# A change to a kernel

A Trainium2 kernel in raw Bass. Each change is traced through the code before it is run; then its result is given, and at the end why.

## The inputs

The reference program's inputs, by name, type and shape:

~~~text
x: float32 [16, 64, 512]
ctx_1024: float32 [16, 1601, 512]
L0_xattn_Wq: float32 [512, 512]
L0_xattn_bq: float32 [512]
L0_xattn_Wkv: float32 [512, 1024]
L0_xattn_bkv: float32 [1024]
L0_xattn_Wout: float32 [512, 512]
L0_xattn_bout: float32 [512]
L0_attn_Wq: float32 [512, 512]
L0_attn_Wk: float32 [512, 512]
L0_attn_Wv: float32 [512, 512]
L0_attn_Wo: float32 [512, 512]
L0_ffn_w1: float32 [8, 2048, 512]
L0_ffn_w2: float32 [8, 512, 1024]
L0_ffn_router_w: float32 [8, 512]
~~~

## The kernel

This version passes the check below. Parts that the changes do not touch are left out, as marked.

~~~python
from contextlib import ExitStack
import concourse.bass as bass
from concourse import mybir
F32 = mybir.dt.float32
F32R = mybir.dt.float32r
U32 = mybir.dt.uint32
I32 = mybir.dt.int32
ALU = mybir.AluOpType
ACT = mybir.ActivationFunctionType
AX = mybir.AxisListType
P = 128
B, LQ, D = 16, 64, 512
LC = 1601
H, HD = 16, 32
# ... lines 15 to 17 left out
NT = B * LQ
TT = NT // P
# ... lines 20 to 24 left out
CHUNKS = 6
CHUNK_W = [CW] * (CHUNKS - 1) + [LC2 - CW * (CHUNKS - 1)]
CHUNK_MAX = CHUNK_W[-1]
TAIL = LC - (JT - 1) * P
E, INTER = 8, 1024
# ... lines 30 to 40 stand in the diff
REGION = REGION_BLOCKS * BLOCK
ZERO_PIECES = -(-(E * REGION + BLOCK) // (ZERO_ROWS * (B - 1)))
# ... lines 43 to 70 left out
def positive(value):
    return not isinstance(value, int) or value > 0
def build(nc, x, ctx, wq, bq, wk, wv, bk, bv, wout, bout, lwq, lwk, lwv, lwo, router, w1, w2, out):
# ... lines 74 to 77 left out
    rows_out = nc.dram_tensor("rows_out", (SLOTS * BLOCK, D), F32, kind="Internal").ap()
# ... lines 79 to 84 left out
def cross_attention(nc, ident, x, ctx, wq, bq, wk, wv, bk, bv, q_parts, attn_t, inv_t, rows_in, rows_out):
    with ExitStack() as mem:
        def sb(name, shape, dt=F32):
            return mem.enter_context(nc.sbuf_tensor(name, shape, dt))
# ... lines 89 to 200 left out
        def _(sp):
# ... lines 202 to 209 left out
            def store_o(b):
                for s in range(2):
                    for e in range(2):
                        row = 2 * HD * s + HD * e
                        to = attn_t.rearrange("(g p) n -> p g n", p=P)[row:row + HD, :, bass.ds(b * LQ, LQ)]
                        sp.dma_start(to, o_t[row:row + HD, :, LQ * e:LQ * e + LQ]).then_inc(o_stored, 16)
            def load_q(b, half):
                for part in range(2):
                    for e in range(2):
                        for copy in range(2):
                            src = q_parts[part].rearrange("(n e r) t -> e r n t", e=2, r=HD)[
                                e, :, 4 * half:4 * half + 4, bass.ds(b * LQ, LQ)]
                            row = 2 * HD * copy + HD * e
                            sp.dma_start(q_blocks[half][row:row + HD, :, part, LQ * e:LQ * e + LQ].bitcast(F32), src
                                         ).then_inc(q_loaded[half], 16)
            def spread_inv(b, par):
                sp.wait_ge(inv_done, PAIRS * (b + 1))
                one = inv_t[bass.ds(b, 1)]
# ... lines 228 to 230 left out
                for s in range(2):
                    for e in range(2):
                        row = 2 * HD * s + HD * e
                        src = one.rearrange("a (g s) e q -> s e (a g) q", s=2)[s, e]
                        sp.dma_start(inv_rows[row:row + HD, :, :], src.unsqueeze(0).to_broadcast([HD, DT, LQ])
# ... lines 236 to 242 stand in the diff
                for p in range(PAIRS):
                    if p == 1 and positive(b):
                        sp.wait_ge(o_final, b)
                        store_o(b - 1)
                    if kv:
                        for k in range(pieces * p // PAIRS, pieces * (p + 1) // PAIRS):
                            sp.dma_start(rows_flat[bass.ds(b * pieces + k, 1)].rearrange("a p c -> (a p) c"), zeros[:]
# ... lines 250 to 295 left out
        def _(pool):
            def split_ctx(b, c, ks):
# ... lines 298 to 302 left out
                nc.gpsimd.tensor_tensor(ctx_lo[c % 2][:, 0:w], ctx_raw[c % 2][:, 0:w],
                                        ctx_hi[c % 2][:, 0:w].bitcast(F32), ALU.subtract).then_inc(ctx_lo_done, 1)
# ... lines 305 to 313 left out
            def batch(b, par, kv):
                chunks = CHUNKS * (b + 1) + (2 if isinstance(b, int) and b == 0 else 1)
                for p in range(PAIRS):
# ... lines 317 to 321 left out
                    nc.gpsimd.tensor_tensor(v_parts[:, :, 1, :], v[par][:, :, 64 * p:64 * p + 64],
                                            v_parts[:, :, 0, :].bitcast(F32), ALU.subtract).then_inc(v_lo_done, 1)
# ... lines 324 to 331 left out
            nc.gpsimd.affine_select(out=ident[:], in_=ident[:], compare_op=ALU.not_equal, fill=1.0, base=0,
                                    pattern=[[-1, P]], channel_multiplier=1).then_inc(ident_made, 1)
# ... lines 334 to 347 left out
        def _(dve):
            def split_ctx(b, c):
# ... lines 350 to 352 left out
                if positive(n - 1):
                    before, at = (b, c - 2) if c >= 2 else (b - 1, c - 2 + CHUNKS)
                    lasts = START_LAST_OF_CHUNK if isinstance(before, int) and before == 0 else LAST_OF_CHUNK
                    dve.wait_ge(kv_done, NU * before + lasts[at] + 1)
# ... lines 357 to 367 left out
            def outputs(n, p):
# ... lines 369 to 373 left out
                nc.vector.tensor_tensor(o_mid[:], ps_o[0:64, 0], o_low[:], ALU.add).then_inc(o_step, 1)
                dve.wait_ge(o_step, 2 * n + 2)
                nc.vector.tensor_tensor(o_t[64 * s:64 * s + 64, g, :], ps_o[0:64, 1], o_mid[:], ALU.add).then_inc(o_done, 1)
            def divide(batches):
# ... lines 378 to 381 left out
                nc.vector.tensor_tensor(both, both, rows_inv, ALU.mult).then_inc(o_scaled, 1)
# ... lines 383 to 385 left out
            def guard(n, p):
                q = p % 2
                dve.wait_ge(scores_done, n + 1)
                nc.vector.tensor_reduce(row_max[:, q:q + 1], ps_s[:, S0:S0 + LC], AX.X, ALU.max).then_inc(max_done, 1)
# ... lines 390 to 397 left out
            def rest(n, g, kv):
                m, k, j = rows(TG[g][0]), len(TG[g]), TG[g][0]
                dve.wait_ge(pt_hi_done, n * NG + g + 1)
                nc.vector.tensor_tensor(probs_t[0:m, j:j + k, 1, :], ps_turned[kv][g][0:m, 0:k, :],
                                        probs_t[0:m, j:j + k, 0, :].bitcast(F32), ALU.subtract).then_inc(pt_lo_done, 1)
# ... lines 403 to 431 left out
            def rest_of_values():
                dve.wait_ge(w_hi_done, DT + 1)
                nc.vector.tensor_tensor(wv_lo[:], wv_raw, wv_hi[:].bitcast(F32), ALU.subtract).then_inc(w_lo_done, 1)
            def norm_x():
# ... lines 436 to 441 left out
                nc.vector.tensor_scalar(std[:], mean_var[:, :, 1], LN_EPS, None, ALU.add).then_inc(var_done, 1)
# ... lines 443 to 445 left out
                for t in range(TT):
                    nc.vector.tensor_scalar(xs[:, t, :], xs[:, t, :], mean_var[:, t, 0:1], rstd[:, t:t + 1],
                                            ALU.subtract, ALU.mult).then_inc(xn_done, 1)
            def rest_of_query(n):
# ... lines 450 to 452 left out
                nc.vector.scalar_tensor_tensor(
                    out=q_lo[n % 2], in0=ps_s[:, n % 4 * BANK:(n % 4 + 1) * BANK], scalar=bq_sb[:, n // 2:n // 2 + 1],
                    in1=q_hi[n % 2].bitcast(F32), op0=ALU.add, op1=ALU.subtract).then_inc(q_lo_done, 1)
# ... lines 456 to 458 left out
            nc.vector.tensor_tensor(ctx_lo[0][:, 0:DT * CHUNK_W[0]], ctx_raw[0][:, 0:DT * CHUNK_W[0]],
                                    ctx_hi[0][:, 0:DT * CHUNK_W[0]].bitcast(F32), ALU.subtract).then_inc(ctx_lo_done, 1)
# ... lines 461 to 484 left out
        def _(act):
            def copy_unit(b, par, n):
# ... lines 487 to 496 left out
                else:
                    m = rows(which)
                    nc.scalar.copy(v[par][0:m, which, :], ps_kv[bank][0:m, :]).then_inc(kv_copied, 1)
# ... lines 500 to 678 left out
class Tail:
    def __init__(self, nc, mem):
        def sb(name, shape, dt=F32):
            return mem.enter_context(nc.sbuf_tensor(name, shape, dt))
# ... lines 683 to 687 left out
        def room(name, *tensors):
            at = nc.sbuf_base
            at = -(-at // 32) * 32
# ... lines 691 to 719 left out
        self.at = placed
# ... lines 721 to 731 left out
def finish_rows(nc, eng, m, r, then, sems):
# ... lines 733 to 735 left out
    nc.vector.tensor_scalar(m.xn[:, r, :], m.x2[:, r, :], m.mean_var[:, r, 0:1], m.rstd[:, r:r + 1],
                            ALU.subtract, ALU.mult).then_inc(xn_done, 1)
def start_rows(nc, eng, m, t, source_ready, then, sems):
# ... lines 739 to 742 left out
    nc.vector.tensor_scalar(m.std[:, t:t + 1], m.mean_var[:, t, 1:2], LN_EPS, None, ALU.add).then_inc(var_done, 1)
SPLIT = ("lwq", "lwk", "lwv")
def output_projection(nc, ident, m, x, attn_t, wout, bout, lwq, lwk, lwv, lwo, router):
    with ExitStack() as stage:
# ... lines 747 to 782 left out
        def _(act):
            for t in range(TT + 1):
# ... lines 785 to 791 left out
                if t < len(SPLIT):
                    act.wait_ge(w_loaded[SPLIT[t]], 16)
                    nc.scalar.copy(m.at[SPLIT[t] + "_hi"][:], w_raw[SPLIT[t]]).then_inc(w_hi_done, 1)
        @block.gpsimd
        def _(pool):
            for i, name in enumerate(SPLIT):
                pool.wait_ge(w_hi_done, i + 1)
                nc.gpsimd.tensor_tensor(m.at[name + "_lo"][:], w_raw[name], m.at[name + "_hi"][:].bitcast(F32),
                                        ALU.subtract).then_inc(w_lo_done, 1)
        @block.vector
        def _(dve):
            steps = [0]
            def then(ins):
                steps[0] += 1
                ins.then_inc(step, 1)
                dve.wait_ge(step, steps[0])
            def add_bias(t):
                dve.wait_ge(x_loaded[t // 2], 16)
                nc.vector.tensor_tensor(xs[:, t, :], xs[:, t, :], m.bout_sb[:], ALU.add).then_inc(x_biased, 1)
            def ready(t):
# ... lines 812 to 815 left out
                nc.vector.tensor_tensor(m.x2[:, t, :], ps[t % 2][:], xs[:, t, :], ALU.add).then_inc(x_added, 1)
# ... lines 817 to 851 left out
def attend_route_and_experts(nc, ident, m, rows_in, rows_out, w1, w2, out):
    with ExitStack() as mem:
        def sb(name, shape, dt=F32):
            return mem.enter_context(nc.sbuf_tensor(name, shape, dt))
# ... lines 856 to 871 left out
        lane = sb("lane", [P, E])
        triangle = sb("triangle", [P, P])
        all_ones = sb("all_ones", [P, P])
        before = sb("before", [P, P], F32R)
# ... lines 876 to 882 stand in the diff
        top_at = sb("top_at", [P, TT, 8], U32)
# ... lines 884 to 887 left out
        at = sb("at", [P, TT, 2, E])
# ... lines 889 to 906 stand in the diff
        swapped = sb("swapped", [P, TT])
# ... lines 908 to 913 left out
        counts = sb("counts", [P, E])
        rows = m.at["rows"]
        rows_hi, rows_lo, silu, y, w2_raw = ([m.at[f"{n}{i}"] for i in range(2)]
                                             for n in ("rows_hi", "rows_lo", "silu", "y", "w2_raw"))
        RAW = 4
        AHEAD = 2
# ... lines 920 to 922 left out
        w2_hi, w2_lo, y_hi, y_lo, down = (m.at[n] for n in ("w2_hi", "w2_lo", "y_hi", "y_lo", "down"))
        taken = xn
        stored_mark = sb("stored_mark", [P, 2])
        ps_pair = [mem.enter_context(nc.psum_tensor(f"ps_pair{i}", [P, 2, BANK], F32)) for i in range(2)]
        ps_one = [mem.enter_context(nc.psum_tensor(f"ps_one{i}", [P, BANK], F32)) for i in range(4)]
        ps_kv, ps_heads = ps_pair
        ps_v, ps_ks, ps_proj, ps_turn = ps_one
        ps_up, ps_d = ps_pair, ps_one[0:RB]
# ... lines 931 to 946 left out
        pool_consts, rank_consts = sem("pool_consts"), sem("rank_consts")
        routed, logits_read, chosen_done = sem("routed"), sem("logits_read"), sem("chosen")
        counted, ranked, ranks_read, placed = sem("counted"), sem("ranked"), sem("ranks_read"), sem("placed")
        totalled, step, tables_done, lifted_done, exp_done = (
# ... lines 951 to 957 left out
        rows_turned, rows_hi_done, rows_lo_done = sem("rows_turned"), sem("rows_hi"), sem("rows_lo")
        up_done, silu_done, y_done, y_hi_done, y_lo_done = sem("up"), sem("silu"), sem("y"), sem("y_hi"), sem("y_lo")
        parts_done, down_free, down_stored = sem("down_parts"), sem("down_free"), sem("down_stored")
# ... lines 961 to 966 left out
        def mapped_to(n):
            if n < TT:
# ... lines 969 to 1006 stand in the diff
                    sp.dma_start(w1_raw[u % RAW][:], w1[bass.ds(e, 1), u].rearrange(
                        "a p (t s c) -> (a p) t s c", t=DT, s=2)).then_inc(w1_loaded[u % RAW], 16)
                    if u % WC == WC - 1:
                        c = u // WC
                        k = NW2 * s + c
                        if positive(k - 1):
                            sp.wait_ge(w2_lo_done, k - 1)
                        sp.dma_start(w2_raw[c % 2][:], w2[bass.ds(e, 1), c].rearrange(
                            "a p (k n) -> (a p) k n", k=WC)).then_inc(w2_loaded[c % 2], 16)
            sp.wait_ge(made, NF)
            sp.wait_ge(mapped, NF)
            over_slots(sp, slot)
# ... lines 1019 to 1021 left out
                sp.dma_start(ov[:, t, :], x2[:, t, :]).then_inc(stored, 16)
# ... lines 1023 to 1044 stand in the diff
                    nc.gpsimd.indirect_dma_start(
                        out=rows_in, out_offset=bass.IndirectOffsetOnAxis(ap=place[:, r, j:j + 1], axis=0),
                        in_=xn[:, r, :], in_offset=None).then_inc(dispatched, 16)
            last = over_slots(pool, slot)
            pool.wait_ge(combine_ready, 1)
            pool.wait_ge(dispatched, 16 * 2 * TT)
            for k in range(2):
                pool.wait_ge(down_stored, 16 * (last + k))
                nc.gpsimd.tensor_tensor(stored_mark[:, k:k + 1], ident[:, 0:1], ident[:, 1:2], ALU.subtract
# ... lines 1054 to 1063 left out
        def _(act):
            def split_w1(s, u):
                n = IT * s + u
                act.wait_ge(w1_loaded[u % RAW], 16 * (s * (IT // RAW) + u // RAW + 1))
                if positive(n - RAW + 1):
                    act.wait_ge(up_done, n - RAW + 1)
                nc.scalar.copy(w1_hi[u % RAW][:], w1_raw[u % RAW][:]).then_inc(w1_hi_done, 1)
            def split_w2(s, c):
                act.wait_ge(w2_loaded[c % 2], 16 * (s * (NW2 // 2) + c // 2 + 1))
# ... lines 1073 to 1101 stand in the diff
                        split_w1(s + 1, u + AHEAD - IT)
                    if u == 0 and not first:
                        split_w2(s - 1, NW2 - 1)
# ... lines 1105 to 1119 stand in the diff
                    act.wait_ge(mapped, n - 1)
                nc.scalar.activation(expo[n % 2][:], low[n % 2][:], ACT.Exp).then_inc(expo_done, 1)
            act.wait_ge(zero_done, 5)
            for t in range(STEPS):
# ... lines 1124 to 1132 left out
                if 0 <= r < TT:
# ... lines 1134 to 1136 left out
                    nc.scalar.copy(att_t[r % 2][:], ps_r).then_inc(att_copied, 1)
# ... lines 1138 to 1140 left out
                    nc.scalar.activation(m.std[:, r:r + 1], m.std[:, r:r + 1], ACT.Sqrt).then_inc(norm_sems[1], 1)
                r = t - TURN
# ... lines 1143 to 1159 stand in the diff
            def then(ins):
                steps[0] += 1
                ins.then_inc(step, 1)
                dve.wait_ge(step, steps[0])
            def split_w1(s, u):
# ... lines 1165 to 1211 stand in the diff
                then(nc.vector.tensor_tensor(swapped[:], out_f[:, :, 0], out_f[:, :, 1], ALU.is_gt))
                then(nc.vector.tensor_tensor(kept[:], out_f[:, :, 0], out_f[:, :, 1], ALU.is_lt))
            def combine_weights():
                dve.wait_ge(exp_done, 1)
                then(nc.vector.tensor_reduce(total[:], lifted[:, :, 0:E], AX.X, ALU.add))
                then(nc.vector.reciprocal(total[:], total[:]))
                then(nc.vector.tensor_tensor(share[:], lifted[:, :, E:E + 2], total[:].unsqueeze(2).to_broadcast([P, TT, 2]),
                                             ALU.mult))
                for j in range(2):
# ... lines 1221 to 1238 stand in the diff
            for i in range(2):
                nc.vector.memset(v_two[i], 0.0).then_inc(zero_done, 1)
# ... lines 1241 to 1249 left out
            for n in range(NF + 1):
# ... lines 1251 to 1255 left out
                if n >= 1:
                    r = n - 1
# ... lines 1258 to 1264 stand in the diff
            def ready(t):
                dve.wait_ge(proj_done, t + 1)
                nc.vector.tensor_tensor(x2[:, t, :], ps_proj[:], x2[:, t, :], ALU.add).then_inc(x_added, 1)
                dve.wait_ge(x_added, t + 1)
            def choose(r):
# ... lines 1270 to 1277 left out
                nc.vector.tensor_tensor(chosen[:, r, :], picked[:, r, 0], picked[:, r, 1], ALU.add).then_inc(chosen_done, 1)
                dve.wait_ge(chosen_done, r + 1)
                dve.wait_ge(counted, r + 1)
                nc.vector.tensor_tensor(taken_before[:, r + 1, :], taken_before[:, r, :].bitcast(F32),
                                        chosen[:, r, :].bitcast(F32), ALU.add).then_inc(counted, 1)
            def assign(r):
# ... lines 1284 to 1288 left out
                nc.vector.tensor_copy(place[:, r, :], place_f[:, r, :]).then_inc(placed, 1)
            dve.wait_ge(consts_done, 1)
            for t in range(STEPS):
# ... lines 1292 to 1296 left out
                if 0 <= r < TT:
# ... lines 1298 to 1304 left out
                    nc.vector.tensor_tensor(
                        kv_blocks[r % 2][:, :, :, P:].rearrange("p g b c -> p (g b) c"),
                        head_of[:].unsqueeze(1).to_broadcast([P, 2 * DT, DT]),
                        KEY_SUMS.unsqueeze(2).to_broadcast([P, 2 * DT, DT]), ALU.mult).then_inc(blocks_done, 1)
                r = t - HEADS
                if 0 <= r < TT:
# ... lines 1311 to 1315 left out
                    for i in range(2):
                        last = nc.vector.tensor_tensor(
                            att[r % 2][:, i * 2 * P:(i + 1) * 2 * P].rearrange("p (g h c) -> p g h c", g=2, h=DT),
                            heads[:, i, :, 0:P].rearrange("p g (h c) -> p g h c", h=DT),
                            den[r % 2][:, i].unsqueeze(3).to_broadcast([P, 2, DT, HD]), ALU.mult)
# ... lines 1321 to 1324 left out
                if 0 <= r < TT:
                    start_rows(nc, dve, m, r, ready, then, norm_sems)
# ... lines 1327 to 1345 stand in the diff
                    dve.wait_ge(taken_done[t], 16 * (k + 1))
                    if n:
                        dve.wait_ge(weighed, n)
                    nc.vector.scalar_tensor_tensor(out=x2[:, t, :], in0=taken[:, t, :], scalar=weight[:, t, k:k + 1],
                                                   in1=x2[:, t, :], op0=ALU.mult, op1=ALU.add).then_inc(weighed, 1)
        @block.tensor
        def _(pe):
            def product(to, still, moving):
                for k in range(DT):
                    for i, (a, b) in enumerate(((0, 0), (0, 1), (1, 0))):
                        last = nc.tensor.matmul(to, still[a][:, k, :], moving[b][:, k, :],
                                                start=(k == 0 and i == 0), stop=(k == DT - 1 and i == 2))
                return last
            def turn_rows(s, r):
                if r == 0:
                    pe.wait_ge(rows_loaded, 16 * (s + 1))
                if positive(RB * s + r) and not is_first(s):
                    pe.wait_ge(rows_lo_done, RB * s + r)
# ... lines 1364 to 1370 stand in the diff
                    pe.wait_ge(rows_lo_done, RB * (s + 1))
                if positive(n - 1):
                    pe.wait_ge(y_done, n - 1)
                for side in range(2):
# ... lines 1375 to 1389 stand in the diff
                                                stop=(k == IT - 1 and i == 2))
                last.then_inc(parts_done, 1)
# ... lines 1392 to 1401 left out
            def rank(t):
# ... lines 1403 to 1406 left out
                pe.wait_ge(logits_read, r + 1)
                pe.wait_ge(chosen_done, r + 1)
# ... lines 1409 to 1421 stand in the diff
                if n >= 4:
# ... lines 1423 to 1512 left out
            for r in range(RB):
# ... lines 1514 to 1520 stand in the diff
    import numpy as np
# ... lines 1522 to 1547 left out
    args.append(nc.dram_tensor(_OUT, (NT, D), F32, kind="ExternalOutput").ap())
# ... lines 1549 to 1552 left out
~~~

## The check

Each version is built for the chip and then run in the instruction-level simulator with its race detector on. The run must end, and the outputs must be finite and agree with the reference within bounds. A version can fail by a data race, a semaphore race, a deadlock, NaN or inf, wrong values, a read of memory that it has not written, or a refusal by the build. The simulator fills memory that was never written with NaN and refuses most reads of bytes that still belong to an earlier tile.

## Change 1, to the kernel above

~~~diff
--- before.py
+++ after.py
@@ -30,11 +30,12 @@
 IT = INTER // P
 BANK = 512
 BLOCK = 384
-SLOTS = (2 * NT + E * (BLOCK - 1)) // BLOCK
-SLOTS += SLOTS % 2
 RB = BLOCK // P
-SLOTS_MIN = -(-2 * NT // BLOCK)
-PAIRS_MAX, PAIRS_MIN = (SLOTS - 2) // 2, (SLOTS_MIN - 1) // 2
+WIDTH = [min(BLOCK, -(-(2 * NT // (k + 1)) // 2) * 2) for k in range(E)]
+LAST_RB = -(-WIDTH[-1] // P)
+PAIRS_MAX = (2 * NT // (BLOCK + 1) + 1) // 2
+EXTRA = 2 * PAIRS_MAX + 1
+SLOTS = E + 2 * PAIRS_MAX
 ZERO_W = 256
 ZERO_ROWS = P * ZERO_W // D
 REGION_BLOCKS = -(-NT // BLOCK)
@@ -236,7 +237,7 @@
                                      ).then_inc(inv_loaded, 16)
             def batch(b, par, kv):
                 if not kv:
-                    tail = rows_out[(2 * PAIRS_MIN + 2) * BLOCK:, :].rearrange("(p r) d -> p (r d)", p=P)
+                    tail = rows_out[E * BLOCK:, :].rearrange("(p r) d -> p (r d)", p=P)
                     w = zeros.shape[1]
                     sp.dma_start(tail.rearrange("p (r c) -> p r c", c=w),
                                  zeros[:].unsqueeze(1).to_broadcast([P, tail.shape[1] // w, w])).then_inc(tail_zeroed, 16)
@@ -876,7 +877,20 @@
         ones = sb("ones", [P, P], F32R)
         region_base = sb("region_base", [P, E])
         limit = sb("limit", [P, E, REGION_BLOCKS])
-        slot_no = sb("slot_no", [P, SLOTS + 1])
+        slot_no = sb("slot_no", [P, E])
+        rank_of = sb("rank_of", [P, E])
+        key = sb("key", [P, E])
+        pairwise = sb("pairwise", [P, E, E])
+        sorted_f = sb("sorted_f", [P, E])
+        is_last = sb("is_last", [P, EXTRA])
+        to_last = sb("to_last", [P, EXTRA])
+        overflow_at = sb("overflow_at", [P, E])
+        overflow_by = sb("overflow_by", [P, E])
+        main_at = sb("main_at", [P, E])
+        at_main = sb("at_main", [P, TT, 2])
+        at_over = sb("at_over", [P, TT, 2])
+        at_limit = sb("at_limit", [P, TT, 2])
+        last_row = sb("last_row", [P, 1])
         pair_from = sb("pair_from", [P, PAIRS_MAX])
         logits = sb("logits", [P, TT, E])
         top = sb("top", [P, TT, 8])
@@ -889,18 +903,18 @@
         place_f = sb("place_f", [P, TT, 2])
         place = sb("place", [P, TT, 2], U32)
         blocks = sb("blocks", [P, E])
-        over = sb("over", [P, E, REGION_BLOCKS])
+        over = sb("over", [P, E, REGION_BLOCKS - 1])
         up_to = sb("up_to", [P, E, E])
         end = sb("end", [P, E])
         first = sb("first", [P, E])
-        past = sb("past", [P, SLOTS + 1, E - 1])
+        past = sb("past", [P, EXTRA, E - 1])
         skip = sb("skip", [P, E - 1])
-        slot_f = sb("slot_f", [P, SLOTS + 1])
-        row_f = sb("row_f", [P, SLOTS + 1])
+        slot_f = sb("slot_f", [P, E - 1 + EXTRA])
+        row_f = sb("row_f", [P, E - 1 + EXTRA])
         pair_f = sb("pair_f", [P, PAIRS_MAX])
         pairs_f = sb("pairs_f", [P, 1])
-        slot_expert = sb("slot_expert", [1, SLOTS + 1], I32)
-        slot_row = sb("slot_row", [1, SLOTS + 1], I32)
+        slot_expert = sb("slot_expert", [1, E - 1 + EXTRA], I32)
+        slot_row = sb("slot_row", [1, E - 1 + EXTRA], I32)
         slot_pairs = sb("slot_pairs", [1, 1], I32)
         out_f = sb("out_f", [P, TT, 2])
         out_place = sb("out_place", [P, 2, TT], U32)
@@ -969,38 +983,37 @@
                 return q_t[:, n // 2, (n % 2) * BANK:(n % 2 + 1) * BANK]
             return k_f[:, n - TT, :]
         def over_slots(engine, slot):
-            slot(0, 0, False)
+            for k in range(E - 1):
+                slot(k, k % 2, False, WIDTH[k])
             engine.wait_ge(tables_done, 3)
-            pairs = engine.value_load(slot_pairs[0:1, 0:1], min_val=PAIRS_MIN, max_val=PAIRS_MAX)
+            pairs = engine.value_load(slot_pairs[0:1, 0:1], min_val=0, max_val=PAIRS_MAX)
             with engine.Fori(0, PAIRS_MAX) as i:
                 with engine.If(i < pairs):
-                    slot(i * 2 + 1, 1, False)
-                    slot(i * 2 + 2, 0, False)
-            slot(pairs * 2 + 1, 1, True)
-            return pairs * 2 + 1
+                    slot(i * 2 + E - 1, 1, False, BLOCK)
+                    slot(i * 2 + E, 0, False, BLOCK)
+            slot(pairs * 2 + E - 1, 1, True, WIDTH[E - 1])
+            return pairs * 2 + E - 1
         def is_first(s):
             return isinstance(s, int) and s == 0
         @block.sync
         def _(sp):
             def load_rows(s):
-                if is_first(s):
-                    row = 0
-                else:
+                if positive(s):
                     sp.wait_ge(rows_turned, s * RB)
-                    row = sp.value_load(slot_row[0:1, bass.ds(s, 1)], min_val=0, max_val=E * REGION)
+                row = sp.value_load(slot_row[0:1, bass.ds(s, 1)], min_val=0, max_val=E * REGION)
                 sp.dma_start(rows[:], rows_in[bass.ds(row, BLOCK), :].rearrange("(r p) d -> p r d", p=P)
                              ).then_inc(rows_loaded, 16)
-            def slot(s, par, last):
-                e = 0 if is_first(s) else sp.value_load(slot_expert[0:1, bass.ds(s, 1)], min_val=0, max_val=E - 1)
+            def slot(s, par, last, width):
+                if is_first(s):
+                    sp.wait_ge(tables_done, 1)
+                e = sp.value_load(slot_expert[0:1, bass.ds(s, 1)], min_val=0, max_val=E - 1)
                 for u in range(IT):
                     n = IT * s + u
                     if u == RAW and is_first(s):
                         sp.wait_ge(dispatched, 16 * 2 * TT)
+                        sp.wait_ge(tables_done, 2)
                         load_rows(0)
                     if u == IT // 2 and not last:
-                        if is_first(s):
-                            sp.wait_ge(tables_done, 3)
-                            sp.wait_ge(rows_turned, RB)
                         load_rows(s + 1)
                     if positive(n - RAW + 1):
                         sp.wait_ge(w1_lo_done, n - RAW + 1)
@@ -1023,22 +1036,21 @@
             sp.wait_ge(stored, 16 * TT)
         @block.gpsimd
         def _(pool):
-            def slot(s, par, last):
+            def slot(s, par, last, width):
                 for c in range(NW2):
                     pool.wait_ge(w2_hi_done, NW2 * s + c + 1)
                     nc.gpsimd.tensor_tensor(w2_lo[:, WC * c:WC * c + WC, :], w2_raw[c % 2][:],
                                             w2_hi[:, WC * c:WC * c + WC, :].bitcast(F32), ALU.subtract
                                             ).then_inc(w2_lo_done, 1)
             nc.gpsimd.memset(all_ones[:], 1.0).then_inc(pool_consts, 1)
-            for table, pattern, base in ((lane, [[1, E]], 0), (slot_no, [[1, SLOTS + 1]], 0),
-                                         (pair_from, [[2, PAIRS_MAX]], 2), (region_base, [[REGION, E]], 0),
+            for table, pattern, base in ((lane, [[1, E]], 0), (slot_no, [[1, E]], 0),
+                                         (pair_from, [[2, PAIRS_MAX]], 0), (region_base, [[REGION, E]], 0),
                                          (limit, [[REGION, E], [BLOCK, REGION_BLOCKS]], 0)):
                 nc.gpsimd.iota(table[:], pattern=pattern, base=base, channel_multiplier=0,
                                allow_small_or_imprecise_dtypes=True).then_inc(pool_consts, 1)
             pool.wait_ge(pool_consts, 6)
             nc.gpsimd.affine_select(out=triangle[:], in_=all_ones[:], compare_op=ALU.is_gt, fill=0.0, base=0,
                                     pattern=[[1, P]], channel_multiplier=-1).then_inc(pool_consts, 1)
-            nc.gpsimd.memset(limit[:, 0, 0:1], -1.0).then_inc(pool_consts, 1)
             for r in range(TT):
                 pool.wait_ge(placed, r + 1)
                 for j in range(2):
@@ -1073,29 +1085,29 @@
                 if positive(s):
                     act.wait_ge(parts_done, IT * (s - 1) + WC * (c + 1))
                 nc.scalar.copy(w2_hi[:, WC * c:WC * c + WC, :], w2_raw[c % 2][:]).then_inc(w2_hi_done, 1)
-            def round_y(s, u):
+            def round_y(s, u, width):
                 act.wait_ge(y_done, IT * s + u + 1)
                 if positive(s):
                     act.wait_ge(parts_done, IT * (s - 1) + u + 1)
-                nc.scalar.copy(y_hi[:, u, :], y[u % 2][:]).then_inc(y_hi_done, 1)
+                nc.scalar.copy(y_hi[:, u, 0:width], y[u % 2][:, 0:width]).then_inc(y_hi_done, 1)
             def round_rows(s, par, r):
                 act.wait_ge(rows_turned, s * RB + r + 1)
                 nc.scalar.copy(rows_hi[par][:, :, r * P:(r + 1) * P], turned_rows(s, r)).then_inc(rows_hi_done, 1)
-            def store_down(s):
+            def store_down(s, tiles):
                 act.wait_ge(parts_done, IT * (s + 1))
                 if positive(s):
                     act.wait_ge(down_stored, 16 * s)
-                for r in range(RB):
+                for r in range(tiles):
                     nc.scalar.copy(down[:, r, :], ps_d[r][:]).then_inc(down_free, 1)
-                act.wait_ge(down_free, RB * (s + 1))
-                act.dma_start(rows_out[bass.ds(s * BLOCK, BLOCK), :].rearrange("(r p) d -> p r d", p=P), down[:]
-                              ).then_inc(down_stored, 16)
-            def slot(s, par, last):
+                act.wait_ge(down_free, RB * s + tiles)
+                act.dma_start(rows_out[bass.ds(s * BLOCK, P * tiles), :].rearrange("(r p) d -> p r d", p=P),
+                              down[:, 0:tiles, :]).then_inc(down_stored, 16)
+            def slot(s, par, last, width):
                 first = is_first(s)
                 for u in range(IT):
                     n = IT * s + u
                     if u == 0 and not first:
-                        round_y(s - 1, IT - 1)
+                        round_y(s - 1, IT - 1, WIDTH[s - 1] if isinstance(s, int) else BLOCK)
                     if u + AHEAD < IT:
                         split_w1(s, u + AHEAD)
                     elif not last:
@@ -1105,15 +1117,15 @@
                     if u > 0 and u % WC == 0:
                         split_w2(s, u // WC - 1)
                     if u > 0:
-                        round_y(s, u - 1)
+                        round_y(s, u - 1, width)
                     act.wait_ge(up_done, n + 1)
                     if positive(n - 1):
                         act.wait_ge(y_done, n - 1)
-                    nc.scalar.activation(silu[u % 2][:], ps_up[u % 2][:, 0, 0:BLOCK], ACT.Silu).then_inc(silu_done, 1)
+                    nc.scalar.activation(silu[u % 2][:, 0:width], ps_up[u % 2][:, 0, 0:width], ACT.Silu).then_inc(silu_done, 1)
                     if TURN_ROWS < u <= TURN_ROWS + RB and not last:
                         round_rows(s + 1, 1 - par, u - TURN_ROWS - 1)
                 if not first:
-                    store_down(s - 1)
+                    store_down(s - 1, RB)
             for n in range(NF):
                 act.wait_ge(low_done, n + 1)
                 if n >= 2:
@@ -1143,17 +1155,16 @@
                 if 0 <= r < TT:
                     act.wait_ge(turned, r + 1)
                     nc.scalar.copy(xn_t[:, :, r * P:(r + 1) * P], ps_r).then_inc(xnt_done, 1)
-                if t == TT:
-                    for u in range(AHEAD):
-                        split_w1(0, u)
             act.wait_ge(lifted_done, 2)
             nc.scalar.activation(lifted[:], lifted[:], ACT.Exp).then_inc(exp_done, 1)
+            for u in range(AHEAD):
+                split_w1(0, u)
             for r in range(RB):
                 round_rows(0, 0, r)
             end_slot = over_slots(act, slot)
-            round_y(end_slot, IT - 1)
+            round_y(end_slot, IT - 1, WIDTH[-1])
             split_w2(end_slot, NW2 - 1)
-            store_down(end_slot)
+            store_down(end_slot, LAST_RB)
         @block.vector
         def _(dve):
             steps = [0]
@@ -1165,47 +1176,87 @@
                 dve.wait_ge(w1_hi_done, IT * s + u + 1)
                 nc.vector.tensor_tensor(w1_lo[u % RAW][:], w1_raw[u % RAW][:], w1_hi[u % RAW][:].bitcast(F32),
                                         ALU.subtract).then_inc(w1_lo_done, 1)
-            def rest_y(s, u):
+            def rest_y(s, u, width):
                 dve.wait_ge(y_hi_done, IT * s + u + 1)
-                nc.vector.tensor_tensor(y_lo[:, u, :], y[u % 2][:], y_hi[:, u, :].bitcast(F32), ALU.subtract
-                                        ).then_inc(y_lo_done, 1)
+                nc.vector.tensor_tensor(y_lo[:, u, 0:width], y[u % 2][:, 0:width], y_hi[:, u, 0:width].bitcast(F32),
+                                        ALU.subtract).then_inc(y_lo_done, 1)
             def rest_rows(s, par, r):
                 dve.wait_ge(rows_hi_done, s * RB + r + 1)
                 nc.vector.tensor_tensor(rows_lo[par][:, :, r * P:(r + 1) * P], turned_rows(s, r),
                                         rows_hi[par][:, :, r * P:(r + 1) * P].bitcast(F32), ALU.subtract
                                         ).then_inc(rows_lo_done, 1)
+            def by_lane(row):
+                return row.unsqueeze(1).to_broadcast([P, E, E])
+            def by_row(column):
+                return column.unsqueeze(2).to_broadcast([P, E, E])
             def slot_tables():
                 dve.wait_ge(totalled, 1)
                 then(nc.vector.tensor_copy(counts[:], TOTALS))
-                then(nc.vector.tensor_tensor(over[:], counts[:].unsqueeze(2).to_broadcast([P, E, REGION_BLOCKS]), limit[:],
-                                             ALU.is_gt))
+                then(nc.vector.tensor_tensor(key[:], counts[:], region_base[:], ALU.subtract))
+                then(nc.vector.scalar_tensor_tensor(out=key[:], in0=key[:], scalar=float(E), in1=lane[:],
+                                                    op0=ALU.mult, op1=ALU.subtract))
+                then(nc.vector.tensor_tensor(pairwise[:], by_lane(key[:]), by_row(key[:]), ALU.is_gt))
+                then(nc.vector.tensor_reduce(rank_of[:], pairwise[:], AX.X, ALU.add))
+                then(nc.vector.tensor_tensor(pairwise[:], by_lane(rank_of[:]), by_row(slot_no[:]), ALU.is_equal))
+                then(nc.vector.tensor_tensor(pairwise[:], pairwise[:], by_lane(lane[:]), ALU.mult))
+                then(nc.vector.tensor_reduce(sorted_f[:], pairwise[:], AX.X, ALU.add))
+                then(nc.vector.tensor_tensor(over[:], counts[:].unsqueeze(2).to_broadcast([P, E, REGION_BLOCKS - 1]),
+                                             limit[:, :, 1:], ALU.is_gt))
                 then(nc.vector.tensor_reduce(blocks[:], over[:], AX.X, ALU.add))
-                then(nc.vector.tensor_tensor(up_to[:], lane[:].unsqueeze(2).to_broadcast([P, E, E]),
-                                             lane[:].unsqueeze(1).to_broadcast([P, E, E]), ALU.is_ge))
-                then(nc.vector.tensor_tensor(up_to[:], up_to[:], blocks[:].unsqueeze(1).to_broadcast([P, E, E]), ALU.mult))
+                then(nc.vector.tensor_tensor(up_to[:], by_row(lane[:]), by_lane(lane[:]), ALU.is_ge))
+                then(nc.vector.tensor_tensor(up_to[:], up_to[:], by_lane(blocks[:]), ALU.mult))
                 then(nc.vector.tensor_reduce(end[:], up_to[:], AX.X, ALU.add))
-                then(nc.vector.tensor_tensor(past[:], slot_no[:].unsqueeze(2).to_broadcast([P, SLOTS + 1, E - 1]),
-                                             end[:, 0:E - 1].unsqueeze(1).to_broadcast([P, SLOTS + 1, E - 1]), ALU.is_ge))
-                then(nc.vector.tensor_reduce(slot_f[:], past[:], AX.X, ALU.add))
+                then(nc.vector.tensor_scalar(pair_f[:], pair_from[:], end[:, E - 1:E], None, ALU.is_lt))
+                then(nc.vector.tensor_reduce(pairs_f[:], pair_f[:], AX.X, ALU.add))
+                nc.vector.tensor_copy(slot_pairs[:], pairs_f[0:1, :])
+                then(nc.vector.tensor_scalar(pairs_f[:], pairs_f[:], 2.0, None, ALU.mult))
+                some = slot_no[:, 0:EXTRA]
+                then(nc.vector.tensor_tensor(past[:], some.unsqueeze(2).to_broadcast([P, EXTRA, E - 1]),
+                                             end[:, 0:E - 1].unsqueeze(1).to_broadcast([P, EXTRA, E - 1]), ALU.is_ge))
+                then(nc.vector.tensor_reduce(slot_f[:, E - 1:], past[:], AX.X, ALU.add))
+                then(nc.vector.tensor_scalar(is_last[:], some, pairs_f[:, 0:1], None, ALU.is_equal))
+                last = sorted_f[:, E - 1:E]
+                then(nc.vector.tensor_copy(slot_f[:, 0:E - 1], sorted_f[:, 0:E - 1]))
+                then(nc.vector.tensor_scalar(to_last[:], slot_f[:, E - 1:], -1.0, last, ALU.mult, ALU.add))
+                then(nc.vector.tensor_tensor(to_last[:], to_last[:], is_last[:], ALU.mult))
+                then(nc.vector.tensor_tensor(slot_f[:, E - 1:], slot_f[:, E - 1:], to_last[:], ALU.add))
                 nc.vector.tensor_copy(slot_expert[:], slot_f[0:1, :]).then_inc(tables_done, 1)
                 then(nc.vector.tensor_scalar(skip[:], blocks[:, 0:E - 1], -float(BLOCK), float(REGION), ALU.mult, ALU.add))
-                then(nc.vector.tensor_tensor(past[:], past[:], skip[:].unsqueeze(1).to_broadcast([P, SLOTS + 1, E - 1]),
+                then(nc.vector.tensor_tensor(past[:], past[:], skip[:].unsqueeze(1).to_broadcast([P, EXTRA, E - 1]),
                                              ALU.mult))
-                then(nc.vector.tensor_reduce(row_f[:], past[:], AX.X, ALU.add))
-                then(nc.vector.scalar_tensor_tensor(out=row_f[:], in0=slot_no[:], scalar=float(BLOCK), in1=row_f[:],
+                extra_row = row_f[:, E - 1:]
+                then(nc.vector.tensor_reduce(extra_row, past[:], AX.X, ALU.add))
+                then(nc.vector.tensor_scalar(extra_row, extra_row, float(BLOCK), None, ALU.add))
+                then(nc.vector.scalar_tensor_tensor(out=extra_row, in0=some, scalar=float(BLOCK), in1=extra_row,
                                                     op0=ALU.mult, op1=ALU.add))
-                nc.vector.tensor_copy(slot_row[:], row_f[0:1, :]).then_inc(tables_done, 1)
-                then(nc.vector.tensor_scalar(pair_f[:], pair_from[:], end[:, E - 1:E], None, ALU.is_lt))
-                then(nc.vector.tensor_reduce(pairs_f[:], pair_f[:], AX.X, ALU.add))
-                nc.vector.tensor_copy(slot_pairs[:], pairs_f[0:1, :]).then_inc(tables_done, 1)
-            def combine_places():
-                then(nc.vector.tensor_tensor(first[:], end[:], blocks[:], ALU.subtract))
-                then(nc.vector.scalar_tensor_tensor(out=first[:], in0=first[:], scalar=float(BLOCK), in1=region_base[:],
-                                                    op0=ALU.mult, op1=ALU.subtract))
+                then(nc.vector.tensor_scalar(extra_row, extra_row, float(E * REGION), None, ALU.min))
+                then(nc.vector.tensor_scalar(row_f[:, 0:E - 1], sorted_f[:, 0:E - 1], float(REGION), None, ALU.mult))
+                then(nc.vector.tensor_scalar(last_row[:], last, float(REGION), None, ALU.mult))
+                then(nc.vector.tensor_scalar(to_last[:], extra_row, -1.0, last_row[:, 0:1], ALU.mult, ALU.add))
+                then(nc.vector.tensor_tensor(to_last[:], to_last[:], is_last[:], ALU.mult))
+                then(nc.vector.tensor_tensor(extra_row, extra_row, to_last[:], ALU.add))
+                nc.vector.tensor_copy(slot_row[:], row_f[0:1, :]).then_inc(tables_done, 2)
+            def chosen_of(into, table):
                 then(nc.vector.tensor_tensor(
                     at[:].rearrange("p t j e -> p (t j) e"), picked[:].rearrange("p t j e -> p (t j) e"),
-                    first[:].unsqueeze(1).to_broadcast([P, 2 * TT, E]), ALU.mult))
-                then(nc.vector.tensor_reduce(out_f[:], at[:], AX.X, ALU.add))
+                    table[:].unsqueeze(1).to_broadcast([P, 2 * TT, E]), ALU.mult))
+                then(nc.vector.tensor_reduce(into[:], at[:], AX.X, ALU.add))
+            def combine_places():
+                then(nc.vector.tensor_scalar(first[:], rank_of[:], float(E - 1), None, ALU.is_equal))
+                then(nc.vector.tensor_scalar(first[:], first[:], pairs_f[:, 0:1], None, ALU.mult))
+                then(nc.vector.tensor_tensor(first[:], first[:], rank_of[:], ALU.add))
+                then(nc.vector.scalar_tensor_tensor(out=main_at[:], in0=first[:], scalar=float(BLOCK), in1=region_base[:],
+                                                    op0=ALU.mult, op1=ALU.subtract))
+                then(nc.vector.tensor_tensor(overflow_by[:], end[:], blocks[:], ALU.subtract))
+                then(nc.vector.tensor_tensor(overflow_by[:], overflow_by[:], first[:], ALU.subtract))
+                then(nc.vector.tensor_scalar(overflow_by[:], overflow_by[:], float(BLOCK), float((E - 2) * BLOCK),
+                                             ALU.mult, ALU.add))
+                then(nc.vector.tensor_scalar(overflow_at[:], region_base[:], float(BLOCK), None, ALU.add))
+                for into, table in ((at_main, main_at), (at_over, overflow_by), (at_limit, overflow_at)):
+                    chosen_of(into, table)
+                then(nc.vector.tensor_tensor(at_limit[:], place_f[:], at_limit[:], ALU.is_ge))
+                then(nc.vector.tensor_tensor(at_over[:], at_over[:], at_limit[:], ALU.mult))
+                then(nc.vector.tensor_tensor(out_f[:], at_main[:], at_over[:], ALU.add))
                 then(nc.vector.tensor_tensor(out_f[:], out_f[:], place_f[:], ALU.add))
                 then(nc.vector.tensor_tensor(out_place[:, 0, :], out_f[:, :, 0], out_f[:, :, 1], ALU.min))
                 then(nc.vector.tensor_tensor(out_place[:, 1, :], out_f[:, :, 0], out_f[:, :, 1], ALU.max))
@@ -1221,18 +1272,18 @@
                     then(nc.vector.tensor_tensor(cross[:, :, j, 0], share[:, :, j], kept[:], ALU.mult))
                     then(nc.vector.tensor_tensor(cross[:, :, j, 1], share[:, :, 1 - j], swapped[:], ALU.mult))
                 nc.vector.tensor_reduce(weight[:], cross[:], AX.X, ALU.add).then_inc(combine_ready, 1)
-            def slot(s, par, last):
+            def slot(s, par, last, width):
                 for u in range(IT):
                     if u == 0 and not is_first(s):
-                        rest_y(s - 1, IT - 1)
+                        rest_y(s - 1, IT - 1, WIDTH[s - 1] if isinstance(s, int) else BLOCK)
                     if u + AHEAD < IT:
                         split_w1(s, u + AHEAD)
                     elif not last:
                         split_w1(s + 1, u + AHEAD - IT)
                     if u > 0:
-                        rest_y(s, u - 1)
+                        rest_y(s, u - 1, width)
                     dve.wait_ge(silu_done, IT * s + u + 1)
-                    nc.vector.tensor_tensor(y[u % 2][:], ps_up[u % 2][:, 1, 0:BLOCK], silu[u % 2][:], ALU.mult
+                    nc.vector.tensor_tensor(y[u % 2][:, 0:width], ps_up[u % 2][:, 1, 0:width], silu[u % 2][:, 0:width], ALU.mult
                                             ).then_inc(y_done, 1)
                     if TURN_ROWS < u <= TURN_ROWS + RB and not last:
                         rest_rows(s + 1, 1 - par, u - TURN_ROWS - 1)
@@ -1258,7 +1309,7 @@
                     dve.wait_ge(expo_done, r + 1)
                     nc.vector.scalar_tensor_tensor(out=mapped_to(r), in0=ps_map[r % 4], scalar=0.0,
                                                    in1=expo[r % 2][:], op0=ALU.max, op1=ALU.add).then_inc(mapped, 1)
-            dve.wait_ge(pool_consts, 8)
+            dve.wait_ge(pool_consts, 7)
             nc.vector.tensor_copy(before[:], triangle[:]).then_inc(rank_consts, 1)
             nc.vector.tensor_copy(ones[:], all_ones[:]).then_inc(rank_consts, 1)
             nc.vector.tensor_scalar(taken_before[:, 0, :], lane[:], float(REGION // P), None, ALU.mult).then_inc(counted, 1)
@@ -1327,19 +1378,18 @@
                 if t >= TT:
                     choose(t - ROUTE)
                     assign(t - ROUTE)
-                if t == TT + 1:
-                    for u in range(AHEAD):
-                        split_w1(0, u)
             for into, source in ((lifted[:, :, 0:E], logits[:]), (lifted[:, :, E:E + 2], top[:, :, 0:2])):
                 nc.vector.tensor_tensor(into, source, top[:, :, 0:1].to_broadcast([P, TT, into.shape[2]]), ALU.subtract
                                         ).then_inc(lifted_done, 1)
             slot_tables()
             combine_places()
+            for u in range(AHEAD):
+                split_w1(0, u)
             combine_weights()
             for r in range(RB):
                 rest_rows(0, 0, r)
             end_slot = over_slots(dve, slot)
-            rest_y(end_slot, IT - 1)
+            rest_y(end_slot, IT - 1, WIDTH[-1])
             for k in range(2):
                 for t in range(TT):
                     n = TT * k + t
@@ -1364,7 +1414,7 @@
                 for k in range(DT):
                     last = nc.tensor.transpose(turned_rows(s, r)[:, k, :], rows[:, r, k * P:(k + 1) * P], ident[:])
                 last.then_inc(rows_turned, 1)
-            def up(s, par, u):
+            def up(s, par, u, width):
                 n = IT * s + u
                 pe.wait_ge(w1_lo_done, n + 1)
                 if u == 0:
@@ -1375,15 +1425,15 @@
                     for k in range(DT):
                         hi, lo = w1_hi[u % RAW][:, k, side, :], w1_lo[u % RAW][:, k, side, :]
                         for i, (still, moving) in enumerate([(hi, rows_hi[par]), (hi, rows_lo[par]), (lo, rows_hi[par])]):
-                            last = nc.tensor.matmul(ps_up[u % 2][:, side, 0:BLOCK], still, moving[:, k, :],
+                            last = nc.tensor.matmul(ps_up[u % 2][:, side, 0:width], still, moving[:, k, 0:width],
                                                     start=(k == 0 and i == 0), stop=(k == DT - 1 and i == 2))
                 last.then_inc(up_done, 1)
-            def down_part(s, k):
+            def down_part(s, k, tiles):
                 pe.wait_ge(y_lo_done, IT * s + k + 1)
                 pe.wait_ge(w2_lo_done, NW2 * s + k // WC + 1)
                 if k == 0 and positive(s):
                     pe.wait_ge(down_free, RB * s)
-                for r in range(RB):
+                for r in range(tiles):
                     yh, yl = (part[:, k, r * P:(r + 1) * P] for part in (y_hi, y_lo))
                     for i, (still, moving) in enumerate([(yh, w2_hi), (yh, w2_lo), (yl, w2_hi)]):
                         last = nc.tensor.matmul(ps_d[r][:], still, moving[:, k, :], start=(k == 0 and i == 0),
@@ -1409,13 +1459,13 @@
                 nc.tensor.matmul(RANKS, before[:], chosen[:, r, :], start=True, stop=False)
                 pe.wait_ge(counted, r + 1)
                 nc.tensor.matmul(RANKS, ones[:], taken_before[:, r, :], start=False, stop=True).then_inc(ranked, 1)
-            def slot(s, par, last):
+            def slot(s, par, last, width):
                 for u in range(IT):
-                    up(s, par, u)
+                    up(s, par, u, width)
                     if not is_first(s):
-                        if u == 0 and isinstance(s, int) is False:
-                            pe.wait_ge(tables_done, 3)
-                        down_part(s - 1, u)
+                        if u == 0 and isinstance(s, int) and s == 1:
+                            pe.wait_ge(tables_done, 1)
+                        down_part(s - 1, u, RB)
                     if TURN_ROWS <= u < TURN_ROWS + RB and not last:
                         turn_rows(s + 1, u - TURN_ROWS)
             for n in range(NF):
@@ -1514,7 +1564,7 @@
                 turn_rows(0, r)
             end_slot = over_slots(pe, slot)
             for k in range(IT):
-                down_part(end_slot, k)
+                down_part(end_slot, k, LAST_RB)
 _OUT = "out_dram"
 def kernel(x, ctx_1024, L0_xattn_Wq, L0_xattn_bq, L0_xattn_Wkv, L0_xattn_bkv, L0_xattn_Wout, L0_xattn_bout,
            L0_attn_Wq, L0_attn_Wk, L0_attn_Wv, L0_attn_Wo, L0_ffn_w1, L0_ffn_w2, L0_ffn_router_w):
~~~

### Trace

1. Diff in order.
 - Constants: `WIDTH`, `LAST_RB`, `PAIRS_MAX`, `EXTRA`, `SLOTS`; `PAIRS_MIN` goes.
 - The tail zeroing of `rows_out` starts at `E * BLOCK`.
 - New SBUF tables `rank_of`, `key`, `pairwise`, `sorted_f`, `is_last`, `to_last` and others; `slot_expert` and `slot_row` are resized.
 - `over_slots`: seven static slots, then pairs, then a last slot.
 - Sync: waits on `tables_done` move, and every row and expert comes from a table.
 - Pool: the `limit` memset goes, and bases change.
 - ACT and DVE: widths are added, and `split_w1(0, u)` moves later.
 - DVE: new `slot_tables` and `combine_places`; `tables_done` gets +1 and then +2.
 - PE: widths and tile counts are added, with a `tables_done` wait at slot 1.

2. Constants. `2 * NT` = 2048. `WIDTH` = 384 for k = 0..4 (2048//5 = 409, capped), then 342, 292, 256. The expert of rank k holds at most 2048//(k+1) rows: 341, 292 and 256 for the last three. Each of these three widths covers its bound, and every width is even. `LAST_RB` = 2. One extra block needs 385 rows and two need 769, so at most 5 extras exist. `PAIRS_MAX` = 3, `EXTRA` = 7, `SLOTS` = 14. The last slot is at most 13, so the output space fits.

3. Is the ranking a permutation? `key` = 8·count − lane is distinct for every lane. `pairwise[i, j]` is key[j] > key[i], so its sum is the descending rank. `sorted_f[k]` sums j where rank_of[j] == k. `counts` still carries the region base, which the subtraction removes. This closes.

4. Extras. `over` uses `limit[:, :, 1:]`, that is base+384 and base+768, giving 0 to 2 per expert. The removed memset changed only `limit[:, 0, 0:1]`, now unread. `pair_from` = 0, 2, 4 compared with the total gives ceil(total/2). With total 0, pairs = 0; with 1, pairs = 1; with 5, pairs = 3. `pool_consts` receives 1 + 5 + 1 = 7, which matches the new wait.

5. Row table. For extra i of expert e the sum is e·1152 + (i − start + 1)·384, the right overflow block. A dummy extra past the end stays within expert 7's region or reaches 9216, also the cap of `min`. The `is_last` entry at index 2·pairs is replaced by the rank-7 expert and its base row. With pairs = 0, slot 7 is the last; with 3, slot 13 is, at table index 7 + 6 = 13 of 14 entries.

6. `slot_pairs` is copied without an increment, and the next instruction doubles `pairs_f`. Could the write overtake the read, or could readers see `slot_pairs` early? The Trainium skill gives VectorE a strict FIFO queue, and says that the next op does not start until the previous pipeline empties. The copy therefore reads before the doubling writes. Other engines read only at `tables_done` >= 3, reached on a much later VectorE instruction with many completed `then` waits between.

7. `then_inc(tables_done, 2)` on a compute instruction. Waits at 1, 2 and 3 see the values 0, 1, 3. Both 2 and 3 are reached only by the copy of `slot_row`, so no wait passes early. The skill's overview gives compute semaphores an increment of 1. No printed line shows another compute increment of 2, so a build objection is a residual risk.

8. Start-up cycle. Sync waits for `tables_done` 1 before any w1 load. DVE reaches that after `totalled` and `lifted_done`, without needing w1. ACT does `Exp` and then `split_w1(0, ...)`. DVE finishes `combine_places` and waits on `w1_hi_done`, fed by ACT and the loads. At u = 4 sync needs `dispatched` and `tables_done` 2, both already on the way, and loads rows 0. For rows 1 it waits `rows_turned` 3, which PE supplies before slot 0 with `turn_rows(0, r)`. No cycle appears.

9. PE at slot 1 waits `tables_done` 1. `down_part(0, ...)` writes `ps_d = ps_one[0:RB]`, where earlier results lived. The read of `TOTALS` is the first instruction of `slot_tables`, with its own `then` wait, before increment 1. Later table work reads only SBUF. Closed by that increment.

10. Narrow slots. Slot 5 writes 342 columns of `y_hi` and `y_lo`, yet `down_part` reads 384. Columns 342..383 hold slot 4's finite values, and output rows there hold no token. At the first dynamic slot, `round_y(s - 1, IT - 1, BLOCK)` reads 384 columns of `y[1]` though slot 6 wrote 292. The remainder comes from slots 0..5, so it is initialised. The last slot writes 256 columns and multiplies two 128-row tiles, so it has no ragged part.

11. Counts across the slots. `down_free` reaches 3·s before `store_down` of slot s, then 3·s + 2 at the last, whose wait is `RB * s + tiles`. PE waits only `RB * s`. `down_stored` is 16 per slot in both forms. Parities: slot 6 has 0, slot 7 has 1, slot 8 has 0, and the last has 1, since 7 + 2·pairs is odd.

12. Combine addresses. Main: `first`·384 − base, where rank 7 moves by 2·pairs because `pairs_f` is already doubled. Overflow adds (start − first)·384 + 6·384, giving place − base + (6 + start)·384, which is slot 7 + start + j at its own offset. The test `place_f` >= base + 384 picks those. The smaller of a token's two places is never in the last slot, because only one expert lives there, so the first gather's `16 * last` covers it.

13. Coverage of `rows_out`. The tail zeroes rows 3072..5375, 2304 rows or 9216 elements per partition, a multiple of 256. With pairs = 0, slot 7 stores only rows 2688..2943, so 2944..3071 are never written. Does a gather name them? Rank 7 has at most 256 rows, so its places end at 2943. Only an access counted over the whole tensor would touch them. The gather lines are left out. By indices the read is clean; the old tail zeroing hints that a whole-source check could matter.

14. Space: `pairwise` adds 256 bytes and the other tables a few hundred; `past` and `slot_no` shrink. Growth is under 1 KiB. `tensor_scalar` with an immediate and a [P, 1] scalar is legal for VectorE, and all operands are fp32 in SBUF.

15. Weighing. No ordering, table or width fault is found. The riskiest new access is the gather from `rows_out` beside the unwritten rows 2944..3071, closed by the count bound of 256 behind `WIDTH[-1]`. The increment of 2 is a smaller doubt. A pass is forecast, with a read of unwritten memory as the main alternative.

Verdict before the run: it passes the check (chance of passing: 68 in 100).

### Result

The version failed with a data race.

~~~text
RaceCondition: Single-core race (core 0)
WRITE(pairs_f) without proper synchronization with prior op READ(pairs_f) which is DVE instruction #1893, but this WRITE is only synchronized with DVE instructions through #1892.
Prior Instruction I-11008 : DVE TensorCopy wait:S[t_step]>=95 out=[dt.int32@slot_pairs_set:[[1, 1], [1, 1]]] in=[dt.float32@pairs_f_set:[[1, 1], [1, 1]]] 
Current Instruction I-11009 : DVE TensorScalarPtr out=[dt.float32@pairs_f_set:[[1, 128], [1, 1]]] in=[dt.float32@pairs_f_set:[[1, 128], [1, 1]], 2] op0=AluOpType.mult reverse0=False op1=AluOpType.bypass reverse1=False apply_transpose=False is_tensor_scalar_addr=False is_scalar_tensor_tensor=False is_tensor_tensor_scan=False negate_second_output=False  update:S[t_step]++1
~~~

## Trying a fix

The message sets a write of `pairs_f`, the `TensorScalarPtr` with `mult` by 2, against the earlier read of `pairs_f` by DVE instruction #1893, the `TensorCopy` into `slot_pairs`. The write is synchronized only through #1892. The wait `S[t_step]>=95` belongs to the copy and covers the `tensor_reduce` before it. The change moved the copy ahead and dropped its increment, then added an in-place doubling with no wait between. Step 6 dismissed the pair on queue order, which the check does not take for completion. The repair can make DVE wait for the copy before doubling; `then` around the copy does that and leaves `tables_done` at 1 and 3. The copies into `slot_expert` and `slot_row` also lack a wait, but no later printed line rewrites `slot_f` or `row_f`.

~~~diff
--- before.py
+++ after.py
@@ -1209,5 +1209,5 @@
                 then(nc.vector.tensor_scalar(pair_f[:], pair_from[:], end[:, E - 1:E], None, ALU.is_lt))
                 then(nc.vector.tensor_reduce(pairs_f[:], pair_f[:], AX.X, ALU.add))
-                nc.vector.tensor_copy(slot_pairs[:], pairs_f[0:1, :])
+                then(nc.vector.tensor_copy(slot_pairs[:], pairs_f[0:1, :]))
                 then(nc.vector.tensor_scalar(pairs_f[:], pairs_f[:], 2.0, None, ALU.mult))
                 some = slot_no[:, 0:EXTRA]
~~~

With `then`, the copy raises `step` and DVE waits for that count, so the doubling follows the completed read. `steps[0]` renumbers every later wait by itself, and `tables_done` keeps its increments 1 and 2. The later `slot_row` increment also publishes `slot_pairs`. What may still be hidden is an objection to the increment of 2, or to rows 2944 to 3071 of `rows_out` when `pairs` is 0. A pass is the likelier outcome. Chance of passing: 76 in 100.

The patched version passed the check.

The run confirms that waiting for the copy removes the reported race and that the increment of 2 on `tables_done` is accepted; the patched version was not run on a chip. The patch cures the fault and adds only the one wait between the copy and the doubling. The result does not show the value of `pairs`, so the unwritten rows for `pairs` = 0 are not shown to have been tested.

## Why change 1 failed

The deciding rule, as the message shows it: a VectorE write needs a wait or an explicit drain that shows that the earlier read of the same bytes has finished, even on the same engine.

Before the change the copy into `slot_pairs` had no DVE wait directly behind it either. Its increment went to `tables_done`, for which each engine, DVE too, waits later in `over_slots`. What protected these lines was that no later printed line wrote `pairs_f`.

Harm on a chip is unclear. The Trainium skill calls the VectorE queue strict FIFO and measures an unwaited read after a write as stale. The pair here is the reverse, a write after a one-element read, so that measurement does not carry over directly.

The trace in hindsight. Step 6 found the exact pair and closed it wrongly: "The copy therefore reads before the doubling writes." It took issue order and the pipeline drain as completion. The VectorE page qualifies that drain: it is no data-visibility fence, and a next op that is not held starts earlier. Both operations start at partition 0, so the printed operands give no reason for a hold. Step 15's "No ordering, table or width fault is found" falls with it.

Step 7's doubt about the increment of 2 is answered by the patched version, which keeps it and passes. Step 13's rows 2944..3071 stay unwritten in the patched version when `pairs` is 0. The run did not fail on them, but its result does not show whether that case arose.

To carry over. When a change makes a compute engine write a buffer that earlier instructions read, check that every such read, on the same engine too, is covered by a semaphore wait or an explicit drain that the write is ordered after. For two VectorE instructions that conflict, an argument from issue order, or from the pipeline flush after each operation, does not satisfy this race detector.
